# Four-layer graph network with gated, linear, GCN and attention layers

A Trainium2 kernel in raw Bass, and a series of changes to it. Each change is traced through the code, then its result is given.

The kernel runs four graph layers over 1250 nodes, held as ten 128-row tiles, and 20000 edges. Each layer normalises a tile, applies ReLU, transposes it on the tensor engine and multiplies it by weights split into high and low parts; edge counts are built once by one-hot matmuls and reused by the gated, GCN and attention aggregations. The sync and GpSimd queues move tiles between DRAM and SBUF, the scalar engine does the activations and high parts, and the vector engine does most of the arithmetic and the low parts. Buffers sit at fixed offsets, and several tensors share the same bytes at different stages. Hand-written semaphores, counted per tile, per buffer or per half, order everything.

## The inputs

The reference program's inputs, by name, type and shape:

~~~text
x: float32 [1250, 1024]
src: int32 [20000]
dst: int32 [20000]
edge_weight: float32 [20000]
L0_gnn_qmask: float32 [50, 60, 2]
L0_gnn_W1: float32 [1024, 512]
L0_gnn_b1: float32 [512]
L0_gnn_gate_w: float32 [4, 1024, 1]
L0_gnn_gate_b: float32 [4, 1]
L1_gnn_bias: float32 [1024]
L2_gnn_W: float32 [1024, 1024]
L2_gnn_b: float32 [1024]
L3_gnn_W: float32 [1024, 1024]
L3_gnn_a: float32 [1, 2048]
~~~

## The kernel

This version passes the check below. Parts that the changes do not touch are left out, as marked.

~~~python
from contextlib import ExitStack
import concourse.bass as bass
from concourse import mybir
ALU = mybir.AluOpType
ACT = mybir.ActivationFunctionType
AX_X = mybir.AxisListType.X
F32 = mybir.dt.float32
F32R = mybir.dt.float32r
BF16 = mybir.dt.bfloat16
F16 = mybir.dt.float16
I32 = mybir.dt.int32
I16 = mybir.dt.int16
P = 128
D = 1024
HID = 512
GATES = 4
N = 1250
E = 20000
T = -(-N // P)
NP = T * P
KT = D // P
WT_TILES = KT
WIN = 32
QW = P // WIN
WINDOWS = T * QW
CHUNKS = 5
CAP = CHUNKS * P
EP = 125
EC = E // EP
GENERAL_CHUNKS = E // (EP * CHUNKS)
HALF = NP // 2
HT = T // 2
BANK = 512
GRP = 2
GROUPS = T // GRP
GC = GRP * P
SLOTS = 5
EPS_LN = 1e-5
EPS_GAT = 1e-5
SLOPE = 0.1
KIB = 1024
def build_program(nc, x, src, dst, edge_weight, w1, b1, gate_w, gate_b, bias1, w2, b2, w3, att, out):
# ... lines 43 to 45 left out
    R_Y = base
    R_W = R_Y + 80 * KIB
    R_C = R_W + 64 * KIB
    R_X = R_C + T * NP * 2
    R_S = R_X + 32 * KIB
    places = [R_S]
    def at(name, shape, dtype, offset):
        return nc.alloc_sbuf_tensor_at(name, shape, dtype, offset=offset)
    def small(name, shape, dtype):
        size = 4 if dtype in (F32, F32R, I32) else 2
        for n in shape[1:]:
            size *= n
        offset = places[0]
        places[0] = -(-(offset + size) // 32) * 32
        assert places[0] <= limit, name
        return at(name, shape, dtype, offset)
    def sem(name):
        return ctx.enter_context(nc.semaphore(name))
    def sems(name, n):
        return [sem(f"{name}{i}") for i in range(n)]
    ps = ctx.enter_context(nc.psum_tensor("ps", [P, 8 * BANK], F32))
    x1_dram = nc.dram_tensor("x_after_0", (NP, D), F32).ap()
    x2_dram = nc.dram_tensor("x_after_1", (NP, D), F32).ap()
    x3_dram = nc.dram_tensor("x_after_2", (NP, D), F32).ap()
    count_dram = nc.dram_tensor("count_rows", (NP, NP), I16).ap()
    wt_dram = nc.dram_tensor("weight_rows", (NP, D), F32).ap()
# ... lines 72 to 87 left out
    gate_scratch = at("gate_scratch", [P, HID], F32, R_Y + 64 * KIB)
    diag = [at(f"diag{d}", [P, P], F32, R_Y + 66 * KIB + d * P * 4) for d in range(HT)]
    b1_all = at("b1_all", [P, HID], F32, R_Y + 60 * KIB)
    mask = [at(f"mask{k}", [P, HALF], F32, R_W + 5 * KIB * k) for k in range(SLOTS)]
    mask_lo = [at(f"mask_lo{k}", [P, HALF], F32R, R_W + 5 * KIB * k) for k in range(SLOTS)]
    mask_hi = [at(f"mask_hi{k}", [P, HALF], F32R, R_W + 5 * KIB * k + HALF * 4) for k in range(SLOTS)]
    y_all = at("y_all", [P, T, 2, D], F32R, R_Y)
    y_hi = [y_all[:, s, 0, :] for s in range(T)]
    y_lo = [y_all[:, s, 1, :] for s in range(T)]
    bias1_all = at("bias1_all", [P, D], F32, R_Y)
    b2_all = at("b2_all", [P, D], F32, R_X + 16 * KIB)
    cnt2 = [at(f"cnt2_{k}", [P, GC], F32R, R_X + 20 * KIB + k * GC * 4) for k in range(SLOTS)]
    gcn_work = at("gcn_work", [P, D], F32, R_X + 26 * KIB)
    att_all = at("att_all", [P, 2 * D], F32, R_X + 8 * KIB)
    att_e = [at(f"att_e{k}", [P, GC], F32, R_W + 2 * KIB * k) for k in range(SLOTS)]
    att_lo = [at(f"att_lo{k}", [P, GC], F32R, R_W + 2 * KIB * k) for k in range(SLOTS)]
    att_hi = [at(f"att_hi{k}", [P, GC], F32R, R_W + 2 * KIB * k + KIB) for k in range(SLOTS)]
    al_all = at("al_all", [P, NP], F32, R_W + 16 * KIB)
    countT = at("countT", [P, T, NP], I16, R_C)
    count = at("count", [P, T, NP], I16, R_C)
    o = [R_W]
    def build(name, shape, dtype):
        size = 4 if dtype in (F32, I32) else 2
        for n in shape[1:]:
            size *= n
        offset = o[0]
        o[0] += -(-size // 32) * 32
        assert o[0] <= R_C, name
        return at(name, shape, dtype, offset)
# ... lines 117 to 177 left out
        def __init__(self, n):
            self.n = n
        def pairs(self, i):
            return HT * self.n + i
        def tiles(self, t):
            return T * self.n + t
    dense = [Dense(n) for n in range(4)]
    LN_STEPS = 7
# ... lines 186 to 218 left out
    norm_chain = sem("norm_chain")
    norm_root_ready = sem("norm_root_ready")
    dis_ready = sem("dis_ready")
    gw_landed = sem("gw_landed")
    gate_chain = sem("gate_chain")
    gates_ready = sem("gates_ready")
    u_spread = sem("u_spread")
    g_hi_ready = sem("g_hi_ready")
    g_lo_ready = sem("g_lo_ready")
    tanh_ready = sem("tanh_ready")
    mask_ready = sem("mask_ready")
    mask_hi_ready = sem("mask_hi_ready")
    mask_lo_ready = sem("mask_lo_ready")
# ... lines 232 to 273 left out
    NHALF = [1, 2, 2, 2]
    W_RAW = [w1_raw, wt_raw, w2_raw, w3_raw]
    W_HI = [w1_hi, w_hi, w_hi, w_hi]
    W_LO = [w1_lo, w_lo, w_lo, w_lo]
    X_IN = [x, x1_dram, x2_dram, x3_dram]
    TRANSPOSED = ps[:, 0:2 * BANK]
    PRODUCT = [ps[:, (2 + 2 * b) * BANK:(4 + 2 * b) * BANK] for b in range(2)]
    SCRATCH = ps[:, 6 * BANK:8 * BANK]
    def rows(t):
        return bass.ds(t * P, P)
    def split_act(act, d):
        for k in range(KT):
            if k % 2 == 0:
                act.wait_ge(w_landed[k // 2], 16 * (d.n + 1))
            nc.scalar.activation(W_HI[d.n][:, k, :], W_RAW[d.n][:, k, :], ACT.Copy).then_inc(w_hi_ready, 1)
    def split_dve(dve, d):
        for k in range(KT):
            dve.wait_ge(w_hi_ready, KT * d.n + k + 1)
            nc.vector.tensor_tensor(W_LO[d.n][:, k, :], W_RAW[d.n][:, k, :], W_HI[d.n][:, k, :].bitcast(F32),
                                    ALU.subtract).then_inc(w_lo_ready, 1)
    def norm_dve(dve, d, i, b):
# ... lines 295 to 297 left out
        for half in range(2):
            nc.vector.bn_stats(stats[b][:, half, :], xin[b][:, half * 512:(half + 1) * 512]).then_inc(ln_chain, 1)
        settled(dve, ln_chain, LN_STEPS * d.tiles(t) + 2)
        nc.vector.bn_aggr(mv[b][:, :], stats[b][:, :, :].rearrange("p a s -> p (a s)")).then_inc(ln_chain, 1)
        dve.wait_ge(ln_chain, LN_STEPS * d.tiles(t) + 3)
        nc.vector.tensor_scalar(ve, mv[b][:, 1:2], EPS_LN, None, ALU.add).then_inc(var_ready, 1)
        dve.wait_ge(root_ready, d.tiles(t + 1))
        nc.vector.reciprocal(r0, root).then_inc(ln_chain, 1)
        dve.wait_ge(ln_chain, LN_STEPS * d.tiles(t) + 4)
        nc.vector.scalar_tensor_tensor(q, r0, r0, ve, ALU.mult, ALU.mult).then_inc(ln_chain, 1)
        dve.wait_ge(ln_chain, LN_STEPS * d.tiles(t) + 5)
        nc.vector.tensor_scalar(c, q, -0.5, 1.5, ALU.mult, ALU.add).then_inc(ln_chain, 1)
        dve.wait_ge(ln_chain, LN_STEPS * d.tiles(t) + 6)
        nc.vector.tensor_tensor(scale, r0, c, ALU.mult).then_inc(ln_chain, 1)
        dve.wait_ge(ln_chain, LN_STEPS * d.tiles(t) + 7)
        nc.vector.tensor_scalar(q, mv[b][:, 0:1], scale, -1.0, ALU.mult, ALU.mult).then_inc(scale_ready, 1)
    def norm_act(act, d, i, b):
        t = 2 * i + b
        act.wait_ge(var_ready, d.tiles(t + 1))
        nc.scalar.activation(ln[b][:, 1:2], ln[b][:, 0:1], ACT.Sqrt).then_inc(root_ready, 1)
        act.wait_ge(scale_ready, d.tiles(t + 1))
        nc.scalar.activation(xin[b][:, :], xin[b][:, :], ACT.Relu, bias=ln[b][:, 3:4],
                             scale=ln[b][:, 5:6]).then_inc(h_ready, 1)
    def transposed_act(act, d, i, b):
        t = 2 * i + b
        act.wait_ge(h_transposed[b], d.pairs(i + 1))
        act.wait_ge(product_ready[b], d.pairs(i))
        nc.scalar.activation(hT_hi[b][:, :, :].rearrange("p k m -> p (k m)"), TRANSPOSED,
                             ACT.Copy).then_inc(hT_hi_ready, 1)
    def transposed_dve(dve, d, i, b):
        t = 2 * i + b
        dve.wait_ge(hT_hi_ready, d.tiles(t + 1))
        nc.vector.tensor_tensor(hT_lo[b][:, :, :].rearrange("p k m -> p (k m)"), TRANSPOSED,
                                hT_hi[b][:, :, :].rearrange("p k m -> p (k m)").bitcast(F32),
                                ALU.subtract).then_inc(hT_lo_ready, 1)
    def transpose_pe(pe, d, i, b):
        t = 2 * i + b
        pe.wait_ge(h_ready, d.tiles(t + 1))
        pe.wait_ge(hT_lo_ready, d.tiles(t))
        for k in range(KT):
            last = nc.tensor.transpose(TRANSPOSED[:, k * P:(k + 1) * P], xin[b][:, k * P:(k + 1) * P], ident[:, :])
        last.then_inc(h_transposed[b], 1)
    def product_pe(pe, d, i, b, first, transpose_next):
        t = 2 * i + b
        hi, lo = W_HI[d.n], W_LO[d.n]
        pe.wait_ge(hT_lo_ready, d.tiles(t + 1))
        pe.wait_ge(product_read[b], d.pairs(i))
        for k in range(KT):
# ... lines 346 to 357 left out
    def dense_pe(pe, d):
        transpose_pe(pe, d, 0, 0)
        product_pe(pe, d, 0, 0, True, lambda: transpose_pe(pe, d, 0, 1))
        product_pe(pe, d, 0, 1, False, lambda: transpose_pe(pe, d, 1, 0))
        with pe.Fori(1, HT - 1) as i:
            product_pe(pe, d, i, 0, False, lambda: transpose_pe(pe, d, i, 1))
            product_pe(pe, d, i, 1, False, lambda: transpose_pe(pe, d, i + 1, 0))
        product_pe(pe, d, HT - 1, 0, False, lambda: transpose_pe(pe, d, HT - 1, 1))
        product_pe(pe, d, HT - 1, 1, False, None)
# ... lines 367 to 381 left out
    def dense_act(act, d, finish):
        norm_act(act, d, 0, 0)
        split_act(act, d) if d.n != 3 else None
        transposed_act(act, d, 0, 0)
        norm_act(act, d, 0, 1)
        with act.Fori(0, HT - 1) as i:
            transposed_act(act, d, i, 1)
            norm_act(act, d, i + 1, 0)
            finish(i, 0)
            transposed_act(act, d, i + 1, 0)
            norm_act(act, d, i + 1, 1)
            finish(i, 1)
        transposed_act(act, d, HT - 1, 1)
        finish(HT - 1, 0)
        finish(HT - 1, 1)
    def load_weights(eng, d, dram):
        for q in range(4):
            eng.dma_start(W_RAW[d.n][:, 2 * q:2 * q + 2, :],
                          dram[2 * q * P:(2 * q + 2) * P, :].rearrange("(k p) n -> p k n", p=P)
                          ).then_inc(w_landed[q], 16)
    settles = sem("settles")
    def settled(eng, semaphore, value):
        eng.wait_ge(semaphore, value)
        eng.sem_inc(settles, 1)
    @block.sync
    def _(sp):
        sp.dma_start(dst_raw[0:EP, :], dst.rearrange("(p c) -> p c", c=EC)).then_inc(dst_landed, 16)
        d = dense[0]
        sp.dma_start(b1_all[:, :], b1.partition_broadcast(P)).then_inc(consts_landed, 16)
        sp.dma_start(gb[:, :], gate_b.rearrange("k a -> (k a)").partition_broadcast(P)).then_inc(consts_landed, 16)
        sp.dma_start(xin[0][:, :], x[0:P, :]).then_inc(xin_landed[0], 16)
        load_weights(sp, d, w1)
        sp.dma_start(xin[1][:, :], x[P:2 * P, :]).then_inc(xin_landed[1], 16)
        with sp.Fori(1, HT - 1) as i:
            for b in range(2):
                settled(sp, h_transposed[b], d.pairs(i))
                sp.dma_start(xin[b][:, :], x[rows(2 * i + b), :]).then_inc(xin_landed[b], 16)
        sp.wait_ge(h_transposed[0], d.pairs(HT - 1))
        sp.dma_start(xin[0][:, :], x[(T - 2) * P:(T - 1) * P, :]).then_inc(xin_landed[0], 16)
        sp.wait_ge(h_transposed[1], d.pairs(HT - 1))
        sp.dma_start(xin[1][0:N - (T - 1) * P, :], x[(T - 1) * P:N, :]).then_inc(xin_landed[1], 16)
        sp.wait_ge(starts_ready, 1)
        with sp.Fori(0, HT) as i:
            for b in range(2):
                settled(sp, ends_ready, 2 * i)
                settled(sp, wsel_ready, 2 * i)
                for j in range(QW):
                    start = sp.value_load(starts[0:1, bass.ds(QW * (2 * i + b) + j, 1)], min_val=0, max_val=E - CAP)
                    cols = slice(j * CHUNKS, (j + 1) * CHUNKS)
                    for to, of in ((ends_raw[b][:, 0, cols], src), (ends_raw[b][:, 1, cols], dst), (ew[b][:, cols], edge_weight)):
                        sp.dma_start(to, of[bass.ds(start, CAP)].rearrange("(p c) -> p c", c=CHUNKS)).then_inc(ends_landed[b], 16)
        sp.wait_ge(complete_ready, 1)
        whole = sp.value_load(complete[0:1, 0:1], min_val=0, max_val=1)
        with sp.If(whole == 0):
            with sp.Fori(0, T) as a:
                with sp.Fori(0, GENERAL_CHUNKS) as c:
                    settled(sp, gen_used, a * GENERAL_CHUNKS + c)
# ... lines 439 to 446 left out
        for b in range(2):
            sp.wait_ge(weights_stored[b], 16 * WT_TILES // 2)
            sp.wait_ge(count_stored[b], 16 * HT)
        sp.wait_ge(built, 3)
# ... lines 451 to 456 left out
        d = dense[1]
        sp.wait_ge(mask_used[SLOTS - 1], 4 * GATES)
        sp.wait_ge(sum_read, T * GATES)
        load_weights(sp, dense[2], w2)
        sp.wait_ge(half_added, T)
# ... lines 462 to 486 left out
    def _(pool):
# ... lines 488 to 495 left out
        def first_half(i, b, n):
            settled(pool, stored[b], 16 * d.pairs(i))
            pool.dma_start(xres[b][0:n, 0:HID], x[bass.ds((2 * i + b) * P, n), 0:HID]).then_inc(res_landed[b], 16)
            settled(pool, res_landed[b], 16 * d.pairs(i + 1))
            settled(pool, product_read[b], d.pairs(i + 1))
            nc.gpsimd.tensor_tensor(xres[b][:, 0:HID], xres[b][:, 0:HID], g[:, bass.ds(2 * i + b, 1), :].rearrange("p a n -> p (a n)"),
                                    ALU.add).then_inc(res_added, 1)
            settled(pool, res_added, d.tiles(2 * i + b + 1))
            pool.dma_start(x1_dram[rows(2 * i + b), 0:HID], xres[b][:, 0:HID]).then_inc(stored[b], 16)
# ... lines 505 to 509 left out
        PARTS = 5
# ... lines 511 to 573 left out
        def load1(i, b):
            pool.dma_start(xres[b][:, :], x1_dram[rows(2 * i + b), :]).then_inc(res_landed[b], 16)
        def store1(i, b):
            t = 2 * i + b
            settled(pool, product_read[b], d.pairs(i + 1))
            nc.gpsimd.tensor_tensor(xres[b][:, :], xres[b][:, :], bias1_all[:, :], ALU.add).then_inc(res_added, 1)
            settled(pool, res_added, d.tiles(t + 1))
            pool.dma_start(x2_dram[rows(t), :], xres[b][:, :]).then_inc(stored[b], 16)
            settled(pool, stored[b], 16 * d.pairs(i + 1))
# ... lines 583 to 592 left out
        def load2(i, b):
            pool.dma_start(xres[b][:, :], x2_dram[rows(2 * i + b), :]).then_inc(agg_landed[b], 16)
        def store2(i, b):
            settled(pool, agg_read, 2 * i + b + 1)
            pool.dma_start(x3_dram[rows(2 * i + b), :], xres[b][:, :]).then_inc(agg_stored[b], 16)
            settled(pool, agg_stored[b], 16 * (i + 1))
# ... lines 599 to 608 left out
        def load3(i, b):
            pool.dma_start(xres[b][:, :], x3_dram[rows(2 * i + b), :]).then_inc(gat_landed[b], 16)
        def store3(i, b, n):
            settled(pool, gat_added, 2 * i + b + 1)
            pool.dma_start(out[bass.ds((2 * i + b) * P, n), :], xres[b][0:n, :]).then_inc(gat_stored[b], 16)
            settled(pool, gat_stored[b], 16 * (i + 1))
        load3(0, 0)
# ... lines 616 to 621 left out
        store3(HT - 1, 1, N - (T - 1) * P)
    COUNTS = ps[:, 0:NP]
    WEIGHTS = ps[:, 3 * BANK:3 * BANK + D]
    COUNT_T = ps[:, 5 * BANK:5 * BANK + NP]
    BLOCKS = [(0, BANK), (BANK, 2 * BANK), (2 * BANK, NP)]
    SUMS = [ps[:, k * BANK:(k + 1) * BANK] for k in range(HT)]
    U_ALL = ps[:, HT * BANK:HT * BANK + HALF]
    AGG = [ps[:, 2 * j * BANK:(2 * j + 2) * BANK] for j in range(GRP)]
    DEN = [ps[:, (4 + j) * BANK:(4 + j) * BANK + 2] for j in range(GRP)]
    AL_ALL = ps[:, 5 * BANK:5 * BANK + NP]
    def use_of(m):
        return m % 2, m // 2
    @block.scalar
    def _(act):
# ... lines 636 to 661 left out
        with act.If(whole == 0):
            with act.Fori(0, T) as a:
                act.wait_ge(gen_summed, a + 1)
                act.wait_ge(gen_stored, 32 * a)
                nc.scalar.activation(count_f[0][:, :], COUNTS, ACT.Copy,
                                     accum_out=deg[:, bass.ds(a, 1)]).then_inc(gen_copied, 1)
                nc.scalar.activation(weight_row[0][:, :], WEIGHTS, ACT.Copy).then_inc(gen_copied, 1)
                act.wait_ge(gen_transposed, a + 1)
                nc.scalar.activation(countT[:, :, bass.ds(a * P, P)], COUNT_T.rearrange("p (s n) -> p s n", n=P),
                                     ACT.Copy).then_inc(gen_countT_ready, 1)
            act.wait_ge(gen_countT_ready, T)
        act.sem_inc(built, 1)
        act.wait_ge(norm_chain, 2)
        nc.scalar.activation(norm_root[:, :, :], norm[:, :, :], ACT.Sqrt).then_inc(norm_root_ready, 1)
        def g_split(t, count):
            nc.scalar.activation(g_hi[:, t, :], g[:, t, :], ACT.Identity,
                                 scale=dis[:, 0, t:t + 1]).then_inc(g_hi_ready, 1)
        def tanh(q, r, h, s):
            n, k = 2 * HT * q + s, s % SLOTS
            act.wait_ge(mask_used[k], 2 * q + s // SLOTS)
            if s == 0:
                act.wait_ge(u_spread, q + 1)
            if h == 0:
                act.wait_ge(gates_ready, T * r + s + 1)
            nc.scalar.activation(mask[k][:, :], U_ALL, ACT.Tanh, bias=v[:, s:s + 1]).then_inc(tanh_ready, 1)
        def mask_hi_of(q, s):
            n, k = 2 * HT * q + s, s % SLOTS
            act.wait_ge(mask_ready, n + 1)
            nc.scalar.activation(mask_hi[k][:, :], mask[k][:, :], ACT.Copy).then_inc(mask_hi_ready, 1)
        def half_act(q, r, h, split):
            for s in range(2, T):
# ... lines 693 to 705 left out
        def lead_act(q, r, h):
            for s in range(2):
                tanh(q, r, h, s)
                mask_hi_of(q, s)
        act.wait_ge(dis_ready, 1)
        for b in range(2):
            act.wait_ge(product_ready[b], dense[0].pairs(HT))
            act.wait_ge(product_read[b], dense[0].pairs(HT))
        for t in range(T):
# ... lines 715 to 723 left out
        half_act(2 * GATES - 1, GATES - 1, 1, None)
        act.wait_ge(mask_used[SLOTS - 1], 4 * GATES)
        dense_act(act, dense[1], lambda i, b: None)
        def y_act(d, i, b):
            t = 2 * i + b
            act.wait_ge(product_ready[b], d.pairs(i + 1))
            if d.n == 2:
                nc.scalar.activation(y_all[:, bass.ds(t, 1), 0, :].rearrange("p a n -> p (a n)"), PRODUCT[b], ACT.Identity,
                                     scale=dis[:, 1, bass.ds(t, 1)]).then_inc(y_hi_ready, 1)
            else:
                nc.scalar.activation(y_all[:, bass.ds(t, 1), 0, :].rearrange("p a n -> p (a n)"), PRODUCT[b],
                                     ACT.Copy).then_inc(y_hi_ready, 1)
        for b in range(2):
            act.wait_ge(product_ready[b], dense[1].pairs(HT))
        act.wait_ge(res_added, dense[1].tiles(T))
        dense_act(act, dense[2], lambda i, b: y_act(dense[2], i, b))
        def counts_act(grp):
            for s in range(T):
                act.wait_ge(cnt_used[s % SLOTS], 2 * grp + s // SLOTS)
                nc.scalar.activation(cnt2[s % SLOTS][:, :], countT[:, s, bass.ds(grp * GC, GC)],
                                     ACT.Copy).then_inc(cnt_ready, 1)
        for b in range(2):
            act.wait_ge(product_ready[b], dense[2].pairs(HT))
        act.wait_ge(loops_added, T)
        with act.Fori(0, 2) as grp:
            counts_act(grp)
        split_act(act, dense[3])
        with act.Fori(2, GROUPS) as grp:
            counts_act(grp)
        act.wait_ge(agg_read, T)
        dense_act(act, dense[3], lambda i, b: y_act(dense[3], i, b))
        act.wait_ge(al_diag_used, T)
        for b in range(2):
            act.wait_ge(product_ready[b], dense[3].pairs(HT))
        nc.scalar.activation(al_all[:, :], AL_ALL, ACT.Copy).then_inc(al_all_ready, 1)
        def exps(grp, s):
            n = T * grp + s
            act.wait_ge(leaky_ready, n + 1)
            nc.scalar.activation(att_e[s % SLOTS][:, :], att_e[s % SLOTS][:, :], ACT.Exp, scale=-1.0).then_inc(exp_ready, 1)
        def att_hi_of(grp, s):
            n = T * grp + s
            act.wait_ge(att_e_ready, n + 1)
            nc.scalar.activation(att_hi[s % SLOTS][:, :], att_e[s % SLOTS][:, :], ACT.Copy).then_inc(att_hi_ready, 1)
        def elu_act(grp, j):
            act.wait_ge(gat_neg_ready, 2 * grp + j + 1)
            nc.scalar.activation(xin[0][:, :], xin[0][:, :], ACT.Exp).then_inc(gat_exp_ready, 1)
        def attention_act(grp, before):
            for s in range(T):
                exps(grp, s)
                att_hi_of(grp, s)
                if before is not None and s in (2, 4):
                    elu_act(before, s // 2 - 1)
# ... lines 776 to 781 left out
    def _(dve):
# ... lines 783 to 798 left out
        def x1(i, b):
            dve.wait_ge(product_ready[b], d0.pairs(i + 1))
            nc.vector.tensor_tensor(g[:, bass.ds(2 * i + b, 1), :].rearrange("p a n -> p (a n)"), PRODUCT[b][:, 0:HID],
                                    b1_all[:, :], ALU.add).then_inc(product_read[b], 1)
# ... lines 803 to 836 left out
        with dve.If(whole == 0):
            dsel = sel[0][:, :, :, :].rearrange("p k a i -> p k (a i)").rearrange("p k (c m) -> p k c m", m=P)
            STEPS = 8
            with dve.Fori(0, T) as a:
                with dve.Fori(0, GENERAL_CHUNKS) as c:
                    n = a * GENERAL_CHUNKS + c
                    dve.wait_ge(gen_landed, 48 * (n + 1))
                    dve.wait_ge(gen_used, n)
                    nc.vector.tensor_copy(ends[0][0:EP, :, 0:CHUNKS], ends_raw[0][0:EP, :, 0:CHUNKS]).then_inc(gen_chain, 1)
                    nc.vector.tensor_copy(ew_part[0][0:EP, 0, 0:CHUNKS], ew[0][0:EP, 0:CHUNKS]).then_inc(gen_chain, 1)
                    dve.wait_ge(gen_chain, STEPS * n + 2)
                    nc.vector.tensor_tensor(ew_rest[0][0:EP, 0, 0:CHUNKS], ew[0][0:EP, 0:CHUNKS], ew_part[0][0:EP, 0, 0:CHUNKS],
# ... lines 849 to 864 left out
                                                       ALU.mult)
                    last.then_inc(gen_chain, 1)
                    for q in range(CHUNKS):
                        last = nc.vector.tensor_scalar(onehot[q // QW][q % QW][0:EP, :], iota_h[0:EP, :], ends[0][0:EP, 0, q:q + 1],
                                                       None, ALU.is_equal)
                    last.then_inc(gen_ready, 1)
            dve.wait_ge(gen_copied, 2 * T)
            dve.wait_ge(gen_countT_ready, T)
        dve.wait_ge(countT_ready, T)
        nc.vector.tensor_scalar(norm[:, 0, :], deg[:, :], 1.0, None, ALU.max).then_inc(norm_chain, 1)
        nc.vector.tensor_scalar(norm[:, 1, :], deg[:, :], 1.0, None, ALU.add).then_inc(norm_chain, 1)
        dve.wait_ge(norm_root_ready, 1)
        nc.vector.reciprocal(dis[:, :, :], norm_root[:, :, :]).then_inc(norm_chain, 1)
        dve.wait_ge(norm_chain, 3)
        nc.vector.tensor_tensor(norm_step[:, :, :], dis[:, :, :], dis[:, :, :], ALU.mult).then_inc(norm_chain, 1)
        dve.wait_ge(norm_chain, 4)
        nc.vector.tensor_tensor(norm_step[:, :, :], norm_step[:, :, :], norm[:, :, :], ALU.mult).then_inc(norm_chain, 1)
        dve.wait_ge(norm_chain, 5)
        nc.vector.tensor_scalar(norm_step[:, :, :], norm_step[:, :, :], -0.5, 1.5, ALU.mult, ALU.add).then_inc(norm_chain, 1)
        dve.wait_ge(norm_chain, 6)
        nc.vector.tensor_tensor(dis[:, :, :], dis[:, :, :], norm_step[:, :, :], ALU.mult).then_inc(dis_ready, 1)
        dve.wait_ge(dis_ready, 1)
        def gates(t, count, nxt):
            dve.wait_ge(gates_ready, count)
            nc.vector.tensor_tensor_reduce(gate_scratch[:, :], g[:, t, :], gw[:, 0:HID], 1.0, 0.0, ALU.mult, ALU.add,
                                           u[:, t:t + 1]).then_inc(gate_chain, 1)
            dve.wait_ge(gate_chain, 2 * count + 1)
            nc.vector.tensor_scalar(diag[t % HT][:, :], ident[:, :], u[:, t:t + 1], None, ALU.mult).then_inc(gate_chain, 1)
            nc.vector.tensor_tensor_reduce(gate_scratch[:, :], g[:, t, :], gw[:, HID:2 * HID], 1.0, gb_col[:, 0:1], ALU.mult, ALU.add,
                                           v[:, t:t + 1]).then_inc(gates_ready, 1)
        def g_rest(t, done):
            dve.wait_ge(g_hi_ready, done + 1)
            nc.vector.scalar_tensor_tensor(g_lo[:, t, :], g[:, t, :], dis[:, 0, t:t + 1], g_hi[:, t, :].bitcast(F32),
                                           ALU.mult, ALU.subtract).then_inc(g_lo_ready, 1)
        def mask_of(q, h, s):
            n, k = 2 * HT * q + s, s % SLOTS
            dve.wait_ge(tanh_ready, n + 1)
            nc.vector.tensor_tensor(mask[k][:, :], mask[k][:, :], countT[:, s, h * HALF:(h + 1) * HALF], ALU.mult).then_inc(mask_ready, 1)
        def mask_rest(q, s):
            n, k = 2 * HT * q + s, s % SLOTS
            dve.wait_ge(mask_hi_ready, n + 1)
            nc.vector.tensor_tensor(mask_lo[k][:, :], mask[k][:, :], mask_hi[k][:, :].bitcast(F32), ALU.subtract).then_inc(mask_lo_ready, 1)
        def take_sums(q, h):
            for dd in range(HT):
                t = HT * h + dd
                if dd < HT - 1:
                    dve.wait_ge(sum_ready, (HT - 1) * q + dd + 1)
                else:
                    dve.wait_ge(mask_used[SLOTS - 1], 2 * q + 2)
                nc.vector.scalar_tensor_tensor(g[:, t, :], SUMS[dd], dis[:, 0, t:t + 1], g[:, t, :],
                                               ALU.mult, ALU.add).then_inc(sum_read, 1)
        def lead_dve(q, h):
            for s in range(2):
                mask_of(q, h, s)
                mask_rest(q, s)
        def half_dve(q, h, nxt):
            if nxt is not None:
                dve.wait_ge(gw_landed, 16 * (nxt + 1))
                if h == 1:
                    nc.vector.tensor_copy(gb_col[:, :], gb[:, bass.ds(nxt, 1)]).then_inc(gb_chain, 1)
            for s in range(2, T):
                mask_of(q, h, s)
                mask_rest(q, s)
                if nxt is None:
                    continue
                if s < 2 + HT:
                    t = s - 2 + (HT if h == 0 else 0)
                    if s == 2:
                        dve.wait_ge(sum_read, HT * q)
                        dve.wait_ge(gb_chain, nxt + 1)
                        dve.wait_ge(u_spread, q + 1)
                    gates(t, T * nxt + t, nxt)
                    if h == 0:
                        g_rest(t, T * nxt + t)
                if h == 1 and s >= HT:
                    g_rest(s - HT, T * nxt + s - HT)
        dve.wait_ge(gw_landed, 16)
        nc.vector.tensor_copy(gb_col[:, :], gb[:, 0:1]).then_inc(gb_chain, 1)
        dve.wait_ge(gb_chain, 1)
        for t in range(T):
            if t == HT:
                dve.wait_ge(u_spread, 1)
            gates(t, t, 0)
            g_rest(t, t)
        lead_dve(0, 0)
        half_dve(0, 0, None)
        with dve.Fori(0, GATES - 1) as r:
            lead_dve(2 * r + 1, 1)
# ... lines 953 to 962 left out
        def residual(i, b):
            dve.wait_ge(res_landed[b], 16 * d1.pairs(i + 1))
            dve.wait_ge(product_ready[b], d1.pairs(i + 1))
            nc.vector.tensor_tensor(xres[b][:, :], PRODUCT[b], xres[b][:, :], ALU.add).then_inc(product_read[b], 1)
        dense_dve(dve, d1, residual)
        d2 = dense[2]
        def y_rest(i, b):
            t = 2 * i + b
            dve.wait_ge(y_hi_ready, t + 1)
            nc.vector.scalar_tensor_tensor(y_all[:, bass.ds(t, 1), 1, :].rearrange("p a n -> p (a n)"), PRODUCT[b], dis[:, 1, bass.ds(t, 1)],
                                           y_all[:, bass.ds(t, 1), 0, :].rearrange("p a n -> p (a n)").bitcast(F32),
                                           ALU.mult, ALU.subtract).then_inc(product_read[b], 1)
        for b in range(2):
            dve.wait_ge(product_ready[b], d1.pairs(HT))
        for t in range(T):
            nc.vector.tensor_tensor(countT[:, t, t * P:(t + 1) * P], countT[:, t, t * P:(t + 1) * P], ident[:, :],
                                    ALU.add).then_inc(loops_added, 1)
        dense_dve(dve, d2, y_rest)
        def gcn_out(grp, j):
            t = GRP * grp + j
            if j == 0:
                dve.wait_ge(agg_ready, grp + 1)
            else:
                dve.wait_ge(cnt_used[SLOTS - 1], 2 * grp + 2)
            dve.wait_ge(agg_read, t)
            nc.vector.scalar_tensor_tensor(gcn_work[:, :], AGG[j], dis[:, 1, bass.ds(t, 1)], b2_all[:, :],
                                           ALU.mult, ALU.add).then_inc(agg_chain, 1)
            dve.wait_ge(agg_chain, t + 1)
            dve.wait_ge(agg_landed[j], 16 * (grp + 1))
            nc.vector.scalar_tensor_tensor(xres[j][:, :], gcn_work[:, :], 0.0, xres[j][:, :], ALU.max, ALU.add).then_inc(agg_read, 1)
        dve.wait_ge(b2_landed, 16)
        with dve.Fori(0, 2) as grp:
            gcn_out(grp, 0)
            gcn_out(grp, 1)
        split_dve(dve, dense[3])
        with dve.Fori(2, GROUPS) as grp:
            gcn_out(grp, 0)
# ... lines 1000 to 1019 left out
        for b in range(2):
            dve.wait_ge(product_ready[b], d3.pairs(HT))
        for t in range(T):
            if t >= 2:
                dve.wait_ge(al_diag_used, t - 1)
            nc.vector.tensor_scalar(al_diag[t % 2][:, :], ident[:, :], al[:, t:t + 1], None, ALU.mult).then_inc(al_diag_ready, 1)
        def logits(grp, s):
            n, k = T * grp + s, s % SLOTS
            dve.wait_ge(att_used[k], 2 * grp + s // SLOTS)
            nc.vector.tensor_scalar(att_e[k][:, :], al_all[:, bass.ds(grp * GC, GC)], ar[:, s:s + 1], None, ALU.add).then_inc(logit_ready, 1)
            dve.wait_ge(logit_ready, n + 1)
            nc.vector.scalar_tensor_tensor(att_e[k][:, :], att_e[k][:, :], SLOPE, att_e[k][:, :], ALU.mult, ALU.max).then_inc(leaky_ready, 1)
        def att_of(grp, s):
            n, k = T * grp + s, s % SLOTS
            dve.wait_ge(exp_ready, n + 1)
            nc.vector.tensor_tensor(att_e[k][:, :], att_e[k][:, :], count[:, s, bass.ds(grp * GC, GC)], ALU.mult).then_inc(att_e_ready, 1)
        def att_rest(grp, s):
            n, k = T * grp + s, s % SLOTS
            dve.wait_ge(att_hi_ready, n + 1)
            nc.vector.tensor_tensor(att_lo[k][:, :], att_e[k][:, :], att_hi[k][:, :].bitcast(F32), ALU.subtract).then_inc(att_lo_ready, 1)
        GAT_STEPS = 4
        def gat_out(grp, j):
# ... lines 1042 to 1044 left out
            else:
                dve.wait_ge(att_used[SLOTS - 1], 2 * grp + 2)
            nc.vector.tensor_scalar(rden[:, j, 0:1], DEN[j][:, 0:1], EPS_GAT, None, ALU.add).then_inc(gat_chain, 1)
            dve.wait_ge(gat_chain, GAT_STEPS * t + 1)
            nc.vector.reciprocal(rden[:, j, 1:2], rden[:, j, 0:1]).then_inc(gat_chain, 1)
            dve.wait_ge(gat_chain, GAT_STEPS * t + 2)
            dve.wait_ge(gat_added, t)
            nc.vector.tensor_scalar(xin[0][:, :], AGG[j], rden[:, j, 1:2], 0.0, ALU.mult, ALU.min).then_inc(gat_neg_ready, 1)
            nc.vector.tensor_scalar(xin[1][:, :], AGG[j], rden[:, j, 1:2], 0.0, ALU.mult, ALU.max).then_inc(gat_read, 1)
            dve.wait_ge(gat_read, t + 1)
            dve.wait_ge(gat_landed[j], 16 * (grp + 1))
            nc.vector.tensor_tensor(xres[j][:, :], xres[j][:, :], xin[1][:, :], ALU.add).then_inc(gat_chain, 1)
            dve.wait_ge(gat_chain, GAT_STEPS * t + 3)
            dve.wait_ge(gat_exp_ready, t + 1)
            nc.vector.tensor_scalar(xin[0][:, :], xin[0][:, :], -1.0, None, ALU.add).then_inc(gat_chain, 1)
            dve.wait_ge(gat_chain, GAT_STEPS * t + 4)
            nc.vector.tensor_tensor(xres[j][:, :], xres[j][:, :], xin[0][:, :], ALU.add).then_inc(gat_added, 1)
        def attention_dve(grp, before):
            for s in range(T):
                logits(grp, s)
                att_of(grp, s)
                att_rest(grp, s)
                if before is not None and s in (2, 4):
                    gat_out(before, s // 2 - 1)
# ... lines 1069 to 1076 left out
    def _(pe):
        pe.wait_ge(consts_done, 3)
        pe.wait_ge(below_chain, 3)
        nc.tensor.matmul(ps[0:1, 7 * BANK:7 * BANK + WINDOWS], ones[0:EP, 0:1], below_n[0:EP, :],
                         start=True, stop=True).then_inc(below_summed, 1)
        dense_pe(pe, dense[0])
        for b in range(2):
            pe.wait_ge(product_read[b], dense[0].pairs(HT))
        def rows_pe(i, b, weights):
            a = 2 * i + b
            pe.wait_ge(wsel_ready, a + 1)
            pe.wait_ge(counts_copied, a)
            for c in range(CHUNKS):
                r, n = use_of(CHUNKS * b + c)
                pe.wait_ge(onehot_ready, CHUNKS * a + c + 1)
                for lo, hi in BLOCKS:
                    for j in range(QW):
                        last = nc.tensor.matmul(COUNTS[j * WIN:(j + 1) * WIN, lo:hi], sel[b][:, 0, j * CHUNKS + c, :],
                                                onehot[r][j][:, lo:hi], start=(c == 0), stop=(c == CHUNKS - 1))
                if weights:
                    if c == CHUNKS - 1:
                        last.then_inc(counts_ready, 1)
                    if c == 0:
                        pe.wait_ge(weights_copied, a)
                    for lo, hi in BLOCKS[:2]:
                        for k in range(3):
                            for j in range(QW):
                                last = nc.tensor.matmul(WEIGHTS[j * WIN:(j + 1) * WIN, lo:hi], sel[b][:, 1 + k, j * CHUNKS + c, :],
                                                        onehot[r][j][:, lo:hi], start=(c == 0 and k == 0),
                                                        stop=(c == CHUNKS - 1 and k == 2))
                last.then_inc(onehot_used[r], 1)
            pe.wait_ge(counts_copied, a + 1)
            pe.wait_ge(countT_ready, a)
            for s in range(T):
                last = nc.tensor.transpose(COUNT_T[:, s * P:(s + 1) * P], count_f[b][:, s * P:(s + 1) * P], ident[:, :])
            last.then_inc(count_transposed[b], 1)
        with pe.Fori(0, WT_TILES // 2) as i:
            rows_pe(i, 0, True)
            rows_pe(i, 1, True)
        rows_pe(HT - 1, 0, False)
        rows_pe(HT - 1, 1, False)
        pe.wait_ge(captured_ready, 1)
        nc.tensor.matmul(ps[:, 0:1], ones[:, :], captured[:, :], start=True, stop=True).then_inc(captured_summed, 1)
        pe.wait_ge(complete_ready, 1)
        whole = pe.value_load(complete[0:1, 0:1], min_val=0, max_val=1)
        with pe.If(whole == 0):
            dsel = sel[0][:, :, :, :].rearrange("p k a i -> p k (a i)").rearrange("p k (c m) -> p k c m", m=P)
            with pe.Fori(0, T) as a:
                pe.wait_ge(gen_copied, 2 * a)
                for part, blocks in ((COUNTS, BLOCKS), (WEIGHTS, BLOCKS[:2])):
                    for lo, hi in blocks:
# ... lines 1128 to 1142 left out
                last.then_inc(gen_summed, 1)
                pe.wait_ge(gen_copied, 2 * a + 1)
                pe.wait_ge(gen_countT_ready, a)
                for s in range(T):
                    last = nc.tensor.transpose(COUNT_T[:, s * P:(s + 1) * P], count_f[0][:, s * P:(s + 1) * P], ident[:, :])
                last.then_inc(gen_transposed, 1)
            pe.wait_ge(gen_copied, 2 * T)
            pe.wait_ge(gen_countT_ready, T)
        pe.sem_inc(built, 1)
        def spread_u(q):
            pe.wait_ge(gate_chain, 2 * HT * q + 2 * HT)
            pe.wait_ge(tanh_ready, 2 * HT * q)
            for dd in range(HT):
                last = nc.tensor.matmul(U_ALL[:, dd * P:(dd + 1) * P], ones[:, :], diag[dd][:, :], start=True, stop=True)
            last.then_inc(u_spread, 1)
        def half_pe(q, r, h):
            for s in range(T):
                k = s % SLOTS
                if s == HT + 2 and not is_last(q):
                    spread_u(q + 1)
                if h == 0:
                    pe.wait_ge(g_lo_ready, T * r + s + 1)
                pe.wait_ge(mask_lo_ready, 2 * HT * q + s + 1)
                for dd in range(HT):
                    if s == 0:
                        pe.wait_ge(sum_read, HT * q - HT + dd + 1) if q_has_before(q) else None
                    cols = slice(dd * P, (dd + 1) * P)
                    nc.tensor.matmul(SUMS[dd], mask_hi[k][:, cols], g_hi[:, s, :], start=(s == 0), stop=False)
                    nc.tensor.matmul(SUMS[dd], mask_hi[k][:, cols], g_lo[:, s, :], start=False, stop=False)
                    last = nc.tensor.matmul(SUMS[dd], mask_lo[k][:, cols], g_hi[:, s, :], start=False, stop=(s == T - 1))
                    if s == T - 1 and dd < HT - 1:
                        last.then_inc(sum_ready, 1)
                last.then_inc(mask_used[k], 1)
        def q_has_before(q):
            return not (isinstance(q, int) and q == 0)
        def is_last(q):
            return isinstance(q, int) and q == 2 * GATES - 1
        pe.wait_ge(countT_ready, T)
        spread_u(0)
        half_pe(0, 0, 0)
        with pe.Fori(0, GATES - 1) as r:
            half_pe(2 * r + 1, r, 1)
            half_pe(2 * r + 2, r + 1, 0)
        half_pe(2 * GATES - 1, GATES - 1, 1)
        pe.wait_ge(sum_read, T * GATES)
        dense_pe(pe, dense[1])
        for b in range(2):
# ... lines 1190 to 1193 left out
        def gcn_pe(grp):
            for s in range(T):
                k = s % SLOTS
                pe.wait_ge(cnt_ready, T * grp + s + 1)
                for j in range(GRP):
                    if s == 0:
                        pe.wait_ge(agg_chain, GRP * grp - GRP + j + 1) if q_has_before(grp) else None
                    left = cnt2[k][:, j * P:(j + 1) * P]
                    for n in range(2):
# ... lines 1203 to 1243 left out
_INS = ["x", "src", "dst", "edge_weight", "L0_gnn_W1", "L0_gnn_b1", "L0_gnn_gate_w", "L0_gnn_gate_b", "L1_gnn_bias",
        "L2_gnn_W", "L2_gnn_b", "L3_gnn_W", "L3_gnn_a"]
def kernel(**inputs):
# ... lines 1247 to 1251 left out
    for name in _INS:
        a = np.ascontiguousarray(inputs[name])
        arrays[f"in_{name}"] = a
        args.append(nc.dram_tensor(f"in_{name}", a.shape, mybir.dt.from_np(a.dtype), kind="ExternalInput").ap())
    out = nc.dram_tensor("out_x", (N, D), F32, kind="ExternalOutput").ap()
# ... lines 1257 to 1260 left out
~~~

## The check

Each version is built for the chip and then run in the instruction-level simulator with its race detector on. The run must end, and the outputs must be finite and agree with the reference within bounds. A version can fail by a data race (a PSUM bank conflict among them), a semaphore race, a deadlock, NaN or inf, wrong values, a read of memory that it has not written, or a refusal by the build. The simulator fills memory that was never written with NaN and refuses most reads of bytes that still belong to an earlier tile.

## Change 1, to the kernel above

~~~diff
--- before.py
+++ after.py
@@ -91,13 +91,12 @@
     mask = [at(f"mask{k}", [P, HALF], F32, R_W + 5 * KIB * k) for k in range(SLOTS)]
     mask_lo = [at(f"mask_lo{k}", [P, HALF], F32R, R_W + 5 * KIB * k) for k in range(SLOTS)]
     mask_hi = [at(f"mask_hi{k}", [P, HALF], F32R, R_W + 5 * KIB * k + HALF * 4) for k in range(SLOTS)]
+    y_hi = [at(f"y_hi{s}", [P, D], F32R, R_Y + 8 * KIB * s) for s in range(T)]
+    y_lo = [at(f"y_lo{s}", [P, D], F32R, R_Y + 8 * KIB * s + 4 * KIB) for s in range(T)]
     y_all = at("y_all", [P, T, 2, D], F32R, R_Y)
-    y_hi = [y_all[:, s, 0, :] for s in range(T)]
-    y_lo = [y_all[:, s, 1, :] for s in range(T)]
     bias1_all = at("bias1_all", [P, D], F32, R_Y)
     b2_all = at("b2_all", [P, D], F32, R_X + 16 * KIB)
     cnt2 = [at(f"cnt2_{k}", [P, GC], F32R, R_X + 20 * KIB + k * GC * 4) for k in range(SLOTS)]
-    gcn_work = at("gcn_work", [P, D], F32, R_X + 26 * KIB)
     att_all = at("att_all", [P, 2 * D], F32, R_X + 8 * KIB)
     att_e = [at(f"att_e{k}", [P, GC], F32, R_W + 2 * KIB * k) for k in range(SLOTS)]
     att_lo = [at(f"att_lo{k}", [P, GC], F32R, R_W + 2 * KIB * k) for k in range(SLOTS)]
@@ -222,7 +221,7 @@
     gw_landed = sem("gw_landed")
     gate_chain = sem("gate_chain")
     gates_ready = sem("gates_ready")
-    u_spread = sem("u_spread")
+    u_all_ready = sems("u_all_ready", 2)
     g_hi_ready = sem("g_hi_ready")
     g_lo_ready = sem("g_lo_ready")
     tanh_ready = sem("tanh_ready")
@@ -625,7 +624,7 @@
     COUNT_T = ps[:, 5 * BANK:5 * BANK + NP]
     BLOCKS = [(0, BANK), (BANK, 2 * BANK), (2 * BANK, NP)]
     SUMS = [ps[:, k * BANK:(k + 1) * BANK] for k in range(HT)]
-    U_ALL = ps[:, HT * BANK:HT * BANK + HALF]
+    U_ALL = [ps[:, HT * BANK + h * HALF:HT * BANK + (h + 1) * HALF] for h in range(2)]
     AGG = [ps[:, 2 * j * BANK:(2 * j + 2) * BANK] for j in range(GRP)]
     DEN = [ps[:, (4 + j) * BANK:(4 + j) * BANK + 2] for j in range(GRP)]
     AL_ALL = ps[:, 5 * BANK:5 * BANK + NP]
@@ -680,10 +679,10 @@
             n, k = 2 * HT * q + s, s % SLOTS
             act.wait_ge(mask_used[k], 2 * q + s // SLOTS)
             if s == 0:
-                act.wait_ge(u_spread, q + 1)
+                act.wait_ge(u_all_ready[h], r + 1)
             if h == 0:
                 act.wait_ge(gates_ready, T * r + s + 1)
-            nc.scalar.activation(mask[k][:, :], U_ALL, ACT.Tanh, bias=v[:, s:s + 1]).then_inc(tanh_ready, 1)
+            nc.scalar.activation(mask[k][:, :], U_ALL[h], ACT.Tanh, bias=v[:, s:s + 1]).then_inc(tanh_ready, 1)
         def mask_hi_of(q, s):
             n, k = 2 * HT * q + s, s % SLOTS
             act.wait_ge(mask_ready, n + 1)
@@ -735,7 +734,6 @@
                                      ACT.Copy).then_inc(y_hi_ready, 1)
         for b in range(2):
             act.wait_ge(product_ready[b], dense[1].pairs(HT))
-        act.wait_ge(res_added, dense[1].tiles(T))
         dense_act(act, dense[2], lambda i, b: y_act(dense[2], i, b))
         def counts_act(grp):
             for s in range(T):
@@ -932,7 +930,10 @@
                     if s == 2:
                         dve.wait_ge(sum_read, HT * q)
                         dve.wait_ge(gb_chain, nxt + 1)
-                        dve.wait_ge(u_spread, q + 1)
+                        if h == 1:
+                            dve.wait_ge(u_all_ready[1], nxt)
+                        else:
+                            dve.wait_ge(u_all_ready[0], nxt + 1)
                     gates(t, T * nxt + t, nxt)
                     if h == 0:
                         g_rest(t, T * nxt + t)
@@ -943,7 +944,7 @@
         dve.wait_ge(gb_chain, 1)
         for t in range(T):
             if t == HT:
-                dve.wait_ge(u_spread, 1)
+                dve.wait_ge(u_all_ready[0], 1)
             gates(t, t, 0)
             g_rest(t, t)
         lead_dve(0, 0)
@@ -984,12 +985,11 @@
                 dve.wait_ge(agg_ready, grp + 1)
             else:
                 dve.wait_ge(cnt_used[SLOTS - 1], 2 * grp + 2)
-            dve.wait_ge(agg_read, t)
-            nc.vector.scalar_tensor_tensor(gcn_work[:, :], AGG[j], dis[:, 1, bass.ds(t, 1)], b2_all[:, :],
+            nc.vector.scalar_tensor_tensor(xin[j][:, :], AGG[j], dis[:, 1, bass.ds(t, 1)], b2_all[:, :],
                                            ALU.mult, ALU.add).then_inc(agg_chain, 1)
             dve.wait_ge(agg_chain, t + 1)
             dve.wait_ge(agg_landed[j], 16 * (grp + 1))
-            nc.vector.scalar_tensor_tensor(xres[j][:, :], gcn_work[:, :], 0.0, xres[j][:, :], ALU.max, ALU.add).then_inc(agg_read, 1)
+            nc.vector.scalar_tensor_tensor(xres[j][:, :], xin[j][:, :], 0.0, xres[j][:, :], ALU.max, ALU.add).then_inc(agg_read, 1)
         dve.wait_ge(b2_landed, 16)
         with dve.Fori(0, 2) as grp:
             gcn_out(grp, 0)
@@ -1149,17 +1149,18 @@
             pe.wait_ge(gen_copied, 2 * T)
             pe.wait_ge(gen_countT_ready, T)
         pe.sem_inc(built, 1)
-        def spread_u(q):
-            pe.wait_ge(gate_chain, 2 * HT * q + 2 * HT)
-            pe.wait_ge(tanh_ready, 2 * HT * q)
+        def spread_u(h, count):
+            pe.wait_ge(gate_chain, 2 * count)
             for dd in range(HT):
-                last = nc.tensor.matmul(U_ALL[:, dd * P:(dd + 1) * P], ones[:, :], diag[dd][:, :], start=True, stop=True)
-            last.then_inc(u_spread, 1)
+                last = nc.tensor.matmul(U_ALL[h][:, dd * P:(dd + 1) * P], ones[:, :], diag[dd][:, :], start=True, stop=True)
+            last.then_inc(u_all_ready[h], 1)
         def half_pe(q, r, h):
             for s in range(T):
                 k = s % SLOTS
-                if s == HT + 2 and not is_last(q):
-                    spread_u(q + 1)
+                if s == HT + 1 and h == 0:
+                    spread_u_when(1, r)
+                if s == HT + 2 and h == 1:
+                    spread_u_when(0, r + 1)
                 if h == 0:
                     pe.wait_ge(g_lo_ready, T * r + s + 1)
                 pe.wait_ge(mask_lo_ready, 2 * HT * q + s + 1)
@@ -1175,10 +1176,18 @@
                 last.then_inc(mask_used[k], 1)
         def q_has_before(q):
             return not (isinstance(q, int) and q == 0)
-        def is_last(q):
-            return isinstance(q, int) and q == 2 * GATES - 1
+        def spread_u_when(h, r):
+            if h == 1:
+                if isinstance(r, int) and r == 0:
+                    return
+                spread_u(1, T * r + T)
+            else:
+                if isinstance(r, int) and r == GATES:
+                    return
+                spread_u(0, T * r + HT)
         pe.wait_ge(countT_ready, T)
-        spread_u(0)
+        spread_u(0, HT)
+        spread_u(1, T)
         half_pe(0, 0, 0)
         with pe.Fori(0, GATES - 1) as r:
             half_pe(2 * r + 1, r, 1)
~~~

This splits `U_ALL` and its semaphore in two, puts `gcn_out`'s intermediate in `xin[j]`, drops the `agg_read` and `res_added` waits, and gives `y_hi` and `y_lo` their own tensors. Two things are to be checked: whether `spread_u` writes one `U_ALL` half only while no tanh reads their shared bank, and whether `y_act` overwrites `bias1_all` only after `store1`'s last read.

`U_ALL[0]` is `ps[:, 2560:3200]` and `U_ALL[1]` is `ps[:, 3200:3840]`. A bank holds 512 columns, so bank 6 is columns 3072 to 3583, and both halves reach into it. The first `tanh` waits for `u_all_ready[0]` at 1 and `gates_ready` at 1, then reads up to column 3199. `spread_u(1, T)` waits only for `gate_chain` at 20, then writes from column 3200. Those 20 counts come from ten `gates` calls, and the vector engine's first `tanh_ready` wait, in `lead_dve(0, 0)`, stands after them. The tensor engine can therefore write bank 6 while the scalar engine reads it. The PSUM page of the Trainium skill counts that as a collision even on disjoint columns.

`bias1_all` and `y_all` both start at `R_Y`, and the dropped `res_added` line held layer 2's `y_act` behind 20 counts. A second fault is that `y_act` writes `y_all`, while `y_hi` and `y_lo` are now other tensors over its bytes. Both matters belong to layer 2, after all eight gate halves, so the bank conflict is met first.

Verdict: it fails with a data race.

Result: the version failed with a data race.

~~~text
PsumBankConflict: PSUM bank conflict (core 0): PE WRITE(ps) and the earlier Activation READ(ps) both use PSUM bank 6, partitions 0-31, and nothing orders them: the earlier instruction is Activation instruction #78 and engine PE is only synchronized with Activation instructions through #76. Two engines may not access one 2048-byte PSUM bank within the same 32-partition quadrant at the same time, reads included and whether or not their bytes overlap (here partitions 0-127 on Activation and 0-127 on PE): the bank is one single-ported RAM per partition and the hardware does not arbitrate. On trn2 the NEFF runs to completion and NRT reports TRAINIUM_NC_ERROR_TYPE_PSUM_COLLISION (NRT_EXEC_COMPLETED_WITH_ERR, code 1004), a colliding read can return corrupted data and a colliding Activation or DVE write is mostly dropped; measured for every pairing of a PE write, an Activation read or write and a DVE read or write in one block, clean across quadrants and across banks. Order the two with a semaphore wait, or put them on different banks. (neuron-cc's scheduler fences such pairs, in a pass concourse does not run; Tile serializes the accesses to each PSUM bank.)
[cut]
~~~

## Change 2, to the kernel above

~~~diff
--- before.py
+++ after.py
@@ -1048,7 +1048,6 @@
             dve.wait_ge(gat_chain, GAT_STEPS * t + 1)
             nc.vector.reciprocal(rden[:, j, 1:2], rden[:, j, 0:1]).then_inc(gat_chain, 1)
             dve.wait_ge(gat_chain, GAT_STEPS * t + 2)
-            dve.wait_ge(gat_added, t)
             nc.vector.tensor_scalar(xin[0][:, :], AGG[j], rden[:, j, 1:2], 0.0, ALU.mult, ALU.min).then_inc(gat_neg_ready, 1)
             nc.vector.tensor_scalar(xin[1][:, :], AGG[j], rden[:, j, 1:2], 0.0, ALU.mult, ALU.max).then_inc(gat_read, 1)
             dve.wait_ge(gat_read, t + 1)
@@ -1059,6 +1058,7 @@
             nc.vector.tensor_scalar(xin[0][:, :], xin[0][:, :], -1.0, None, ALU.add).then_inc(gat_chain, 1)
             dve.wait_ge(gat_chain, GAT_STEPS * t + 4)
             nc.vector.tensor_tensor(xres[j][:, :], xres[j][:, :], xin[0][:, :], ALU.add).then_inc(gat_added, 1)
+            dve.wait_ge(gat_added, t + 1)
         def attention_dve(grp, before):
             for s in range(T):
                 logits(grp, s)
@@ -1110,7 +1110,9 @@
             for s in range(T):
                 last = nc.tensor.transpose(COUNT_T[:, s * P:(s + 1) * P], count_f[b][:, s * P:(s + 1) * P], ident[:, :])
             last.then_inc(count_transposed[b], 1)
-        with pe.Fori(0, WT_TILES // 2) as i:
+        rows_pe(0, 0, True)
+        rows_pe(0, 1, True)
+        with pe.Fori(1, WT_TILES // 2) as i:
             rows_pe(i, 0, True)
             rows_pe(i, 1, True)
         rows_pe(HT - 1, 0, False)
~~~

This moves the `gat_added` wait in `gat_out` from before the writes of `xin` to the end, and peels the first iteration of the tensor engine's `rows_pe` loop. Two things are to be checked: whether each call's writes of `xin[0]` and `xin[1]` follow the previous call's reads, and whether the peeled calls and the shortened loop keep every semaphore count of `rows_pe`.

`gat_out` runs on the vector engine for tiles 0 to 9 in order. Within call `t`, the add that reads `xin[1]` is awaited through `gat_chain` at `GAT_STEPS * t + 3`. The scalar engine's in-place `ACT.Exp` on `xin[0]` is awaited through `gat_exp_ready`, and the subtraction through `GAT_STEPS * t + 4`. The last add reads `xin[0]` and increments `gat_added`, and the call now ends by waiting for `t + 1`. The next call formerly asked for that same count before writing `xin[0]`. Call 0 formerly asked for 0. Each call's writes thus still follow the previous call's last reads, and the awaited increment comes from an instruction already issued.

`WT_TILES` is 8, so the loop had four trips of two calls. The new text makes two calls with `i` = 0 and three trips for `i` = 1, 2, 3, again eight calls for `a` = 0 to 7. At `a` = 0 `counts_copied`, `weights_copied` and `countT_ready` are awaited at 0, as the first trip did. Each call still adds one to `counts_ready`, one to `count_transposed[b]` and five across `onehot_used`, so every count stands.

Verdict: it passes the check.

Result: the version passed the check.

## Change 3, to the kernel above

~~~diff
--- before.py
+++ after.py
@@ -321,7 +321,6 @@
     def transposed_act(act, d, i, b):
         t = 2 * i + b
         act.wait_ge(h_transposed[b], d.pairs(i + 1))
-        act.wait_ge(product_ready[b], d.pairs(i))
         nc.scalar.activation(hT_hi[b][:, :, :].rearrange("p k m -> p (k m)"), TRANSPOSED,
                              ACT.Copy).then_inc(hT_hi_ready, 1)
     def transposed_dve(dve, d, i, b):
@@ -421,15 +420,19 @@
         sp.wait_ge(h_transposed[1], d.pairs(HT - 1))
         sp.dma_start(xin[1][0:N - (T - 1) * P, :], x[(T - 1) * P:N, :]).then_inc(xin_landed[1], 16)
         sp.wait_ge(starts_ready, 1)
-        with sp.Fori(0, HT) as i:
+        def load_edges(i, b):
+            for j in range(QW):
+                start = sp.value_load(starts[0:1, bass.ds(QW * (2 * i + b) + j, 1)], min_val=0, max_val=E - CAP)
+                cols = slice(j * CHUNKS, (j + 1) * CHUNKS)
+                for to, of in ((ends_raw[b][:, 0, cols], src), (ends_raw[b][:, 1, cols], dst), (ew[b][:, cols], edge_weight)):
+                    sp.dma_start(to, of[bass.ds(start, CAP)].rearrange("(p c) -> p c", c=CHUNKS)).then_inc(ends_landed[b], 16)
+        load_edges(0, 0)
+        load_edges(0, 1)
+        with sp.Fori(1, HT) as i:
             for b in range(2):
-                settled(sp, ends_ready, 2 * i)
-                settled(sp, wsel_ready, 2 * i)
-                for j in range(QW):
-                    start = sp.value_load(starts[0:1, bass.ds(QW * (2 * i + b) + j, 1)], min_val=0, max_val=E - CAP)
-                    cols = slice(j * CHUNKS, (j + 1) * CHUNKS)
-                    for to, of in ((ends_raw[b][:, 0, cols], src), (ends_raw[b][:, 1, cols], dst), (ew[b][:, cols], edge_weight)):
-                        sp.dma_start(to, of[bass.ds(start, CAP)].rearrange("(p c) -> p c", c=CHUNKS)).then_inc(ends_landed[b], 16)
+                settled(sp, ends_ready, 2 * i + b - 1)
+                settled(sp, wsel_ready, 2 * i + b - 1)
+                load_edges(i, b)
         sp.wait_ge(complete_ready, 1)
         whole = sp.value_load(complete[0:1, 0:1], min_val=0, max_val=1)
         with sp.If(whole == 0):
~~~

This drops the `product_ready` wait from `transposed_act`, peels the first pair of edge loads, and gives later loads per-buffer wait counts. Two things are to be checked: whether `h_transposed[b]` alone implies that the products reading the old `hT_hi[b]` have finished, and whether `ends_ready` and `wsel_ready` at `2 * i + b - 1` imply that `ends_raw[b]` and `ew[b]` are free.

`dense_pe` issues the transposes of tile (`i`, 0) from within `product_pe(pe, d, i - 1, 1, ...)`, which follows the whole of the product of (`i - 1`, 0). Those of (`i`, 1) are issued within `product_pe(pe, d, i, 0, ...)`, after the product of (`i - 1`, 1). A layer's first transposes follow every product of the layer before. The TensorE page of the Trainium skill states that matmuls start and complete in program order, and a transpose is a matmul. So `h_transposed[b]` at `d.pairs(i + 1)` already means that the last readers of `hT_hi[b]` are done. `hT_lo[b]` is written after `hT_hi_ready`, so it inherits the order.

Both edge semaphores count tiles: `rows_pe` awaits `wsel_ready` at `a + 1`, and the old waits asked `2 * i` before a pair. Buffer `b` was last used by tile `2 * i + b - 2`, whose count is `2 * i + b - 1`. For `b` = 1 that is the old `2 * i`; for `b` = 0 it is `2 * i - 1`, closing tile `2 * i - 2`. The peeled trip had waited for 0, and `ends_landed[b]` still gains 12 × 16 per tile.

Verdict: it passes the check.

Result: the version passed the check.
